# A change to a kernel

A Trainium2 kernel in raw Bass. Each change is traced through the code before it is run; then its result is given, and at the end why.

## The inputs

From the reference program:

~~~python
kernel_name = 'mk_seq_postln_d2_jaxref_r8_6e283b'
~~~

The reference program's inputs, by name, type and shape:

~~~text
L0_attn_hidden_states: float32 [4, 256, 512]
L0_attn_up_w: float32 [128, 512]
L0_attn_gate_w: float32 [128, 512]
L0_attn_local_point: float32 [128]
L0_attn_local_approx_output: float32 [512, 128]
L0_attn_fuse_weight: float32 [512, 128, 6]
L0_attn_discount_factor: float32 [6]
L0_attn_ffn_gate_w: float32 [1248, 512]
L0_attn_ffn_up_w: float32 [1248, 512]
L0_attn_ffn_down_w: float32 [512, 1248]
L0_ffn_w1: float32 [1376, 512]
L0_ffn_w3: float32 [1376, 512]
L0_ffn_w2: float32 [512, 1376]
L0_ffn_lora_A1: float32 [16, 512]
L0_ffn_lora_B1: float32 [1376, 16]
L0_ffn_lora_A3: float32 [16, 512]
L0_ffn_lora_B3: float32 [1376, 16]
L0_ffn_lora_A2: float32 [16, 1376]
L0_ffn_lora_B2: float32 [512, 16]
L1_attn_in_proj_w: float32 [18560, 512]
L1_attn_conv_w: float32 [10240, 1, 4]
L1_attn_conv_b: float32 [10240]
L1_attn_dt_bias: float32 [128]
L1_attn_D: float32 [128]
L1_attn_norm_w: float32 [8192]
L1_attn_out_proj_w: float32 [512, 8192]
L1_ffn_gate_w: float32 [2048, 512]
L1_ffn_gate_scale: float32 [2048, 1]
L1_ffn_up_w: float32 [2048, 512]
L1_ffn_up_scale: float32 [2048, 1]
L1_ffn_down_w: float32 [512, 2048]
L1_ffn_down_scale: float32 [512, 1]
~~~

## The kernel

This version passes the check below. Parts that the changes do not touch are left out, as marked.

~~~python
from contextlib import ExitStack
import numpy as np
import concourse.bass as bass
from concourse import mybir
ALU = mybir.AluOpType
ACT = mybir.ActivationFunctionType
F32 = mybir.dt.float32
F32R = mybir.dt.float32r
BF16 = mybir.dt.bfloat16
P = 128
N = 1024
HALF = 512
D = 512
KT = D // P
TT = N // P
HT = HALF // P
EPS = 1e-5
# ... lines 18 to 30 left out
GROUPS = 8
# ... lines 32 to 34 left out
CHUNK = 128
CHUNKS = N // CHUNK
BATCH = 4
SEQ = N // BATCH
TAPS = 4
UNITS = INTER // P
UPG = UNITS // GROUPS
PAIRS = UPG // 2
# ... lines 43 to 75 left out
class Shared:
    def __init__(self, nc, ctx, consts_f32):
# ... lines 78 to 80 left out
        self.x = ctx.enter_context(nc.sbuf_tensor("x_tokens", [P, TT, D], F32))
        self.xh = ctx.enter_context(nc.sbuf_tensor("xT_hi", [P, KT, N], F32R))
        self.xl = ctx.enter_context(nc.sbuf_tensor("xT_lo", [P, KT, N], F32R))
        self.ident = ctx.enter_context(nc.sbuf_tensor("identity", [P, P], F32))
        self.abs_totals = ctx.enter_context(nc.sbuf_tensor("abs_totals", [P, 3], F32))
        self.bank = [ctx.enter_context(nc.psum_tensor(f"bank{i}", [P, HALF], F32)) for i in range(8)]
        self.ident_dram = consts_f32[:, 0:P]
def keep_busy(pe, sh, out, count):
    for _ in range(count):
        pe.matmul(out[:, 0:P], sh.ident[:, :], sh.ident[:, :], start=True, stop=True)
class HalfNorm:
    def __init__(self, sh, ctx, tag, hf):
        nc = sh.nc
        sem = lambda n: stage_semaphore(nc, ctx, f"{tag}_{n}")
        self.sh, self.hf = sh, hf
# ... lines 96 to 101 left out
        self.summed = sem("summed")
# ... lines 103 to 112 left out
    def stats_of(self, v, t, summed_here=True):
        if summed_here:
            v.wait_ge(self.summed, t + 1)
        v.bn_stats(self.stats[:, t, :], self.x(t)).then_inc(self.stat, 1)
    def spread(self, v):
# ... lines 118 to 121 left out
        v.tensor_scalar(self.std[:, :], self.mv[:, :, 1], EPS, None, ALU.add).then_inc(self.var_ready, 1)
# ... lines 123 to 125 left out
    def invert(self, v):
# ... lines 127 to 129 left out
        v.scalar_tensor_tensor(out=self.shift[:, :], in0=self.mv[:, :, 0], scalar=-1.0, in1=self.rstd[:, :],
                               op0=ALU.mult, op1=ALU.mult).then_inc(self.rstd_ready, 1)
    def scale(self, v, t):
        v.wait_ge(self.rstd_ready, 1)
        v.tensor_scalar(self.x(t), self.x(t), self.mv[:, t, 0:1], self.rstd[:, t:t + 1], ALU.subtract, ALU.mult)\
# ... lines 135 to 139 left out
    def turn(self, pe, k, bank):
        pe.wait_ge(self.normed, HT)
        for t in range(HT):
            mm = pe.transpose(bank[:, P * t:P * (t + 1)], self.x(t)[:, P * k:P * (k + 1)], self.sh.ident[:, :])
        mm.then_inc(self.turned, 1)
# ... lines 145 to 151 left out
class Ahead:
    def __init__(self, nc, ctx):
# ... lines 154 to 163 left out
        self.ones = sb("ones", [P, P])
# ... lines 165 to 201 left out
def feed_forward(nc, sh, kind, w13_dram, w2_dram, tiles, extra, out_dram=None):
# ... lines 203 to 205 left out
        sh.front = Front(nc)
    front = sh.front
    with Stage(nc) as ctx:
        def sb(name, shape, dt=F32):
            return ctx.enter_context(nc.sbuf_tensor(f"{kind}_{name}", shape, dt))
# ... lines 211 to 294 left out
        def _(sp):
            if kind == "A":
# ... lines 297 to 299 left out
                sp.dma_start(sh.x[:, HT:TT, :], A["x"][:, HT:TT, :]).then_inc(x0_in[1], 16)
# ... lines 301 to 386 left out
        def _(v):
            def half_sum(hf):
                for t in range(HT):
# ... lines 390 to 393 left out
                    if kind == "D":
                        if hf:
                            v.wait_ge(norms[0].summed, t + 1)
                        v.tensor_tensor(scaled_out[:, t, :], sh.bank[t][:, :], down_scale[:, :], ALU.mult).then_inc(scaled, 1)
                    else:
                        x = norms[hf].x(t)
                        v.tensor_tensor(x, sh.bank[t][:, :], x, ALU.add).then_inc(norms[hf].summed, 1)
            def norm_begins(hf, n):
                nm, n = in_pass[hf], norm_step(hf, n)
                if nm is None or n is None:
# ... lines 404 to 413 left out
            def norm_ends(hf, n):
                nm, n = in_pass[hf], norm_step(hf, n)
                if nm is not None and n in (0, 1):
                    for t in (2 * n, 2 * n + 1):
                        nm.stats_of(v, t, nm is not early)
                    if n == 1:
                        nm.spread(v)
            def split13(hf, n, par):
# ... lines 422 to 427 left out
                if kind == "D":
# ... lines 429 to 433 left out
                    for i in range(2):
                        v.wait_ge(above_done, n * 2 + (2 * hf * TL + i + 1))
                        ins = v.scalar_tensor_tensor(out=w13h[:, slot, D * i:D * (i + 1)],
                                                     in0=raw13[:, slot, D * i:D * (i + 1)], scalar=nthr[:, i:i + 1],
                                                     in1=above[:, D * i:D * (i + 1)], op0=ALU.is_ge, op1=ALU.add)
                    ins.then_inc(w13_ready, 1)
                else:
                    v.tensor_scalar(w13h[:, slot, :], raw13_at(hf, n, slot), 1.0, None, ALU.mult).then_inc(w13_hi, 1)
            def split2(hf, n, par):
# ... lines 443 to 448 left out
                if kind == "D":
# ... lines 450 to 454 left out
                    v.scalar_tensor_tensor(out=w2h[:, slot, :], in0=raw2[:, slot, :], scalar=nthr[:, 2:3],
                                           in1=above2[:, :], op0=ALU.is_ge, op1=ALU.add).then_inc(w2_ready, 1)
                else:
                    v.tensor_scalar(w2h[:, slot, :], raw2_at(hf, n, slot), 1.0, None, ALU.mult).then_inc(w2_hi, 1)
            def fold13(n, par):
                for i in range(2):
# ... lines 461 to 463 left out
                    v.scalar_tensor_tensor(out=w, in0=sh.bank[4 + 2 * par + i][:, :], scalar=LORA_SCALE, in1=w,
                                           op0=ALU.mult, op1=ALU.add).then_inc(fold_done, 1)
            def fold2(n, par):
# ... lines 467 to 469 left out
                v.scalar_tensor_tensor(out=w, in0=sh.bank[4 + 2 * par][:, :], scalar=LORA_SCALE, in1=w,
                                       op0=ALU.mult, op1=ALU.add).then_inc(fold2_done, 1)
            def hidden(hf, n, par):
# ... lines 473 to 478 left out
                if kind == "D":
                    v.scalar_tensor_tensor(out=hid[:, slot, :], in0=up,
                                           scalar=scales[:, 1, bass.ds(n, 1)],
                                           in1=gated[:, slot, :], op0=ALU.mult, op1=ALU.mult).then_inc(hid_done, 1)
                else:
                    v.tensor_tensor(hid[:, slot, :], up, gated[:, slot, :], ALU.mult).then_inc(hid_done, 1)
# ... lines 485 to 503 left out
            def front_tiles():
                for n in range(2):
# ... lines 506 to 508 left out
                    v.tensor_scalar(w13h[:, n, :], raw13[:, n, :], 1.0, None, ALU.mult).then_inc(front.w13_hi, 1)
# ... lines 510 to 513 left out
                v.tensor_scalar(w2h[:, 0, :], raw2[:, 0, :], 1.0, None, ALU.mult).then_inc(front.w2_hi, 1)
# ... lines 515 to 527 left out
            for hf in range(2):
                if kind == "A":
# ... lines 530 to 537 left out
                    v.scalar_tensor_tensor(out=kept[:, :], in0=delta[:, :], scalar=-KEEP_RADIUS, in1=kept[:, :],
                                           op0=ALU.is_ge, op1=ALU.mult).then_inc(kept_done, 1)
                    v.wait_ge(kept_done, 3 * hf + 2)
                    v.tensor_tensor(kept[:, :], kept[:, :], delta[:, :], ALU.mult).then_inc(kept_done, 1)
# ... lines 542 to 547 left out
                def body(n, par):
# ... lines 549 to 577 left out
                    if kind == "A" and isinstance(n, int) and n == TL - 2:
                        for m in range(1, ORDERS + 1):
                            i = (ORDERS + 1) * hf + m
                            v.wait_ge(term_hi, i + 1)
                            v.scalar_tensor_tensor(out=term_l[:, m, :], in0=term[:, m, :], scalar=fact[:, m - 1:m],
                                                   in1=f32(term_h[:, m, :]), op0=ALU.mult, op1=ALU.subtract)\
# ... lines 584 to 591 left out
                    for i, slot in size_tiles(hf, n, par) if kind == "B" else ():
# ... lines 593 to 595 left out
                        else:
                            v.wait_ge(stat_added, i)
                            v.tensor_tensor(sh.abs_totals[:, :], sh.abs_totals[:, :], stat_sum[:, slot, :], ALU.add)\
# ... lines 599 to 616 left out
        def _(g):
            def half_add(hf, tiles):
                for t in tiles:
                    x = norms[hf].x(t)
                    g.wait_ge(scaled, HT * hf + t + 1)
                    g.tensor_tensor(x, scaled_out[:, t, :], x, ALU.add).then_inc(norms[hf].summed, 1)
# ... lines 623 to 636 left out
            def power_of(hf, m):
# ... lines 638 to 645 left out
                g.tensor_tensor(power[:, m % 2, :], a, b, ALU.mult).then_inc(power_done, 1)
            def term_of(hf, m):
# ... lines 648 to 654 left out
                g.tensor_tensor(term[:, m, :], a, up_s[:, :], ALU.mult).then_inc(term_done, 1)
# ... lines 656 to 695 left out
        def _(a):
# ... lines 697 to 713 left out
            def norm_begins(hf, n):
                nm, n = in_pass[hf], norm_step(hf, n)
                if nm is not None and n in TURNS and not (kind == "D" and hf) and not turns_late(hf):
# ... lines 717 to 722 left out
            def norm_ends(hf, n):
                nm, n = in_pass[hf], norm_step(hf, n)
                if nm is None or n is None:
# ... lines 726 to 808 left out
        def _(pe):
# ... lines 810 to 812 left out
            def gate_up(hf, n, par):
# ... lines 814 to 817 left out
                for i, done in ((0, gate_mm), (1, up_mm)):
                    out = sh.bank[4 + 2 * slot + i][:, :]
                    for k in range(KT):
                        c = slice(D * i + P * k, D * i + P * (k + 1))
                        if kind == "D":
                            for j, x in enumerate(x_at(hf, k)):
                                mm = pe.matmul(out, w13h[:, slot, c], x, start=(k == 0 and j == 0),
                                               stop=(k == KT - 1 and j == 1))
                        else:
                            mm = three_products(pe, out, (w13h[:, slot, c], w13l[:, slot, c]), x_at(hf, k),
                                                k == 0, k == KT - 1)
                    mm.then_inc(done, 1)
            def down(hf, n, par, first, final):
# ... lines 831 to 833 left out
                for t in range(HT):
                    s = slice(P * t, P * (t + 1))
                    if final and t:
                        mm.then_inc(rows_done, 1)
                    if kind == "D":
                        pe.matmul(sh.bank[t][:, :], hidh[:, slot, s], w2h[:, slot, :], start=first, stop=False)
                        mm = pe.matmul(sh.bank[t][:, :], hidl[:, slot, s], w2h[:, slot, :], start=False, stop=final)
                    else:
                        mm = three_products(pe, sh.bank[t][:, :], (hidh[:, slot, s], hidl[:, slot, s]),
                                            (w2h[:, slot, :], w2l[:, slot, :]), first, final)
                mm.then_inc(down_mm, 1)
            def fold_up(n, par):
# ... lines 846 to 848 left out
                for i in range(2):
                    for k in range(KT):
                        mm = pe.matmul(sh.bank[4 + 2 * par + i][:, P * k:P * (k + 1)],
                                       left[:, D * i + P * k:D * i + P * (k + 1)],
                                       right[:, bass.ds(n * P + B_PAD * i, P)], start=True, stop=True)
                    mm.then_inc(fold_mm, 1)
# ... lines 855 to 859 left out
            def x0_turn(hf):
                pe.wait_ge(x0_in[hf], 16)
                for k in range(KT):
                    for t in range(HT):
                        mm = pe.transpose(sh.bank[k][:, P * t:P * (t + 1)],
                                          sh.x[:, HT * hf + t, P * k:P * (k + 1)], sh.ident[:, :])
                    mm.then_inc(x0_turned, 1)
            if kind == "A":
                pe.wait_ge(ident_in, 16)
                keep_busy(pe, sh, sh.bank[4], 8)
# ... lines 870 to 872 left out
            for hf in range(2):
                if kind == "A":
                    if hf:
                        pe.wait_ge(hid_done, TL)
                    for i in range(2):
                        for k in range(KT):
                            c = slice(D * i + P * k, D * i + P * (k + 1))
                            mm = three_products(pe, sh.bank[6 + i][:, :], (tay_h[:, c], tay_l[:, c]), x_at(hf, k),
                                                k == 0, k == KT - 1)
                        mm.then_inc(tay_mm, 1)
                    if hf == 0:
                        x0_turn(1)
                def body(n, par):
# ... lines 886 to 897 left out
                    turns = nm is not None and n in TURNS
# ... lines 899 to 902 left out
                    if not (isinstance(n, int) and n == 0):
                        if isinstance(n, int) and n == 1 and hf:
                            if kind == "D":
                                pe.wait_ge(scaled, HT)
                            else:
                                pe.wait_ge(norms[0].summed, HT)
# ... lines 909 to 920 left out
                if kind == "A":
                    pe.wait_ge(fuse_ready, ORDERS + 1)
                    for m in range(ORDERS + 1):
# ... lines 924 to 929 left out
                        for t in range(HT):
                            s = slice(P * t, P * (t + 1))
                            mm = three_products(pe, sh.bank[t][:, :], (term_h[:, m, s], term_l[:, m, s]),
                                                (fuse_h[:, m, :], fuse_l[:, m, :]), False, False)
                    mm.then_inc(fused, 1)
# ... lines 935 to 938 left out
            if kind == "A":
                pe.wait_ge(fold_done, 4)
                keep_busy(pe, sh, sh.bank[5], 8)
            if kind == "B":
                keep_busy(pe, sh, sh.bank[4], 12)
# ... lines 944 to 949 left out
ROUNDS = 6
# ... lines 951 to 954 left out
ONE0 = 1
# ... lines 956 to 958 left out
class Unit:
    def __init__(self, g, p, j):
        self.g, self.p, self.j = g, p, j
        self.U = g * UPG + p * 2 + j
# ... lines 963 to 982 left out
def state_space(nc, sh, dram):
    ahead = sh.ahead = Ahead(nc, sh.ctx)
    with Stage(nc) as ctx:
        def sb(name, shape, dt=F32):
            return ctx.enter_context(nc.sbuf_tensor(f"C_{name}", shape, dt))
        def sem(name):
            return stage_semaphore(nc, ctx, f"C_{name}")
        norm = HalfNorm(sh, ctx, "CN", 0)
        bank = sh.bank
        cs_rows = nc.dram_tensor("cs_rows", (HEADS, N), F32, kind="Internal").ap()
        first_rows = nc.dram_tensor("first_rows", (HEADS, 3, BATCH, CHUNK), BF16, kind="Internal").ap()
        cb_rows = nc.dram_tensor("cb_rows", (GROUPS, P, 3 * HALF), F32, kind="Internal").ap()
        raw = sb("raw", [P, 2, 2 * D])
        raw_out = sb("raw_out", [P, 2, D])
        par = sb("par", [P, (UNITS + 1) * PAR])
        par_two = sb("par_two", [P, 2, PAR])
        w_hi, w_lo = sb("w_hi", [P, 2, D], F32R), sb("w_lo", [P, 2, D], F32R)
        out_hi, out_lo = sb("out_hi", [P, 2, D], F32R), sb("out_lo", [P, 2, D], F32R)
        acc = sb("acc", [P, N])
        xd = sb("xd", [P, CHUNKS, P])
        xs = sb("xs", [P, 2, N])
        sg = sb("sg", [P, 2, N])
        decay = sb("decay", [P, ROUNDS, HALF])
        cb = sb("cb", [P, 3, HALF])
        yg_hi, yg_lo = sb("yg_hi", [P, 2, N], F32R), sb("yg_lo", [P, 2, N], F32R)
        sq_sum = sb("sq_sum", [P, N])
        group_out = sb("group_out", [P, TT, D])
        dt_t = sb("dt_t", [P, CHUNKS, HEADS])
        cs_t = sb("cs_t", [P, CHUNKS, HEADS + 2])
        end_t = sb("end_t", [P, BATCH, HEADS])
        cs_second = sb("cs_second", [P, 2, 2 * HALF])
        left, right = sb("left", [P, 2, P], BF16), sb("right", [P, 2, HALF], BF16)
        left_rest, right_rest = sb("left_rest", [P, P], BF16), sb("right_rest", [P, BATCH, REST], BF16)
        minus = sb("minus", [P, 2 * P], BF16)
        first_parts = sb("first_parts", [P, 3, HALF], BF16)
        ones = sb("ones", [P, 1])
        dt_par = sb("dt_par", [P, 2])
        dt_bias, neg_a = dt_par[:, 0:1], dt_par[:, 1:2]
        first_count = sb("first_count", [P, 3])
        ms = sb("ms", [P, TT])
        rstd = sb("rstd", [P, TT])
        raw_bc = ahead.first
        consts_raw = sb("consts_raw", [P, P + HALF])
        ident, mask = consts_raw[:, 0:P], consts_raw[:, P:P + HALF]
        quarters = [group_out[:, 2 * i:2 * i + 2, :].rearrange("p a t -> p (a t)") for i in range(4)]
        dtz, dta, dte = quarters[0:3]
        ends, ends_rest = quarters[3][:, 0:HALF], quarters[3][:, HALF:N]
        dts, cs, reset = sq_sum, sg[:, 0, :], sg[:, 1, :]
        bc_acc = (acc[:, :], xd[:, :, :].rearrange("p c q -> p (c q)"))
        names = """consts_in dtw_in dtw_hi dtw_lo dt_mm dt_chain_a dt_chain_v dt_turned dt_moved cs_out parts_out minus_in minus_set masks_set
            ones_set par_in par_copied raw_bc_in0 raw_bc_in1 bc_w_hi bc_w_lo in_bc bc_tap bc_conv bc_silu cb_mm cb_moved
# ... lines 1034 to 1040 stand in the diff
        raw_bc_in, cb_stored = (S.raw_bc_in0, S.raw_bc_in1), (S.cb_stored0, S.cb_stored1)
        def products(pe, out, w_slot, h):
            for k in range(KT):
                c = slice(P * k, P * (k + 1))
                t = slice(HALF * h, HALF * (h + 1))
                mm = three_products(pe, out, (w_hi[:, w_slot, c], w_lo[:, w_slot, c]),
                                    (sh.xh[:, k, t], sh.xl[:, k, t]), k == 0, k == KT - 1)
            return mm
        def par_of(V, n):
            return par[:, bass.ds(V * PAR + n, 1)]
        def half(h):
            return slice(HALF * h, HALF * (h + 1))
        last = Unit(GROUPS, 0, 0)
        OUT_BANK = (0, 1, 4, 5)
        TAIL_BANK = (0, 1, 4, 5, 6, 7, 3, 2)
        MS_BANK = 7
        def ms_bank(u):
            return bank[2 if u is last else MS_BANK]
        def added_before(u):
            if u.group_first:
                return u.g * (UPG - 1) - 1
            if u.after_group_first:
                return u.g * (UPG - 1)
            return u.g * (UPG - 1) + u.p * 2 + (u.j - 2)
        block = ctx.enter_context(nc.Block())
        @block.sync
        def _(sp):
            sp.dma_start(raw_out[:, 0, :], dram["Cdt"]).then_inc(S.dtw_in, 16)
            sp.dma_start(raw_bc[:, 0, :], dram["Cbc"][0, :, :]).then_inc(raw_bc_in[0], 16)
            sp.dma_start(dt_par[:, :], dram["dt_par"]).then_inc(S.consts_in, 16)
            sp.dma_start(raw_bc[:, 1, :], dram["Cbc"][1, :, :]).then_inc(raw_bc_in[1], 16)
            sp.dma_start(consts_raw[:, :], dram["consts"][:, 0:P + HALF]).then_inc(S.consts_in, 16)
            sp.dma_start(raw[:, 0, :], dram["Cxg"][0, :, 0:2 * D]).then_inc(raw_in[0], 16)
            sp.dma_start(par[:, :].rearrange("p (u c) -> p u c", c=PAR),
                         dram["Cxg"][:, :, 2 * D:2 * D + PAR].rearrange("u p c -> p u c")).then_inc(S.par_in, 16)
            def store_cb(g):
                sp.wait_ge(S.cb_moved, 5 * g + 5)
                sp.dma_start(cb_rows[g, :, :], decay[:, 3 * (g % 2):3 * (g % 2) + 3, :].rearrange("p a t -> p (a t)"))\
                  .then_inc(cb_stored[g % 2], 16)
            for g in range(2, GROUPS):
                if g == 4:
                    sp.wait_ge(S.dt_chain_v, DT_V)
                    sp.dma_start(cs_rows, cs).then_inc(S.cs_out, 16)
# ... lines 1084 to 1121 left out
            def load_cb(u):
# ... lines 1123 to 1125 left out
                wait(sp, S.m_done, u.U * ROUNDS)
# ... lines 1127 to 1147 left out
        def conv(v, src, w, sums, h, i, done, base):
# ... lines 1149 to 1151 left out
            v.scalar_tensor_tensor(out=sums[:, :, i:], in0=src[:, :].rearrange("p (b t) -> p b t", b=2)[:, :, 0:SEQ - i],
                                   scalar=w(TAPS - 1 - i), in1=sums[:, :, i:],
                                   op0=ALU.mult, op1=ALU.add).then_inc(done, 1)
        @block.vector
        def _(v):
# ... lines 1157 to 1170 left out
            def move_cb(g):
# ... lines 1172 to 1174 left out
                for bp in range(2):
                    own = lambda t, c: t.rearrange("p (b c l) -> p b c l", b=2, c=2)[:, :, c, :]
                    v.scalar_tensor_tensor(out=own(e[:, bp, :], 0), in0=mask[:, 0:2 * P].rearrange("p (b l) -> p b l", b=2),
                                           scalar=0.0, in1=own(bank[4 + bp][:, :], 0), op0=ALU.is_ge, op1=ALU.mult)\
# ... lines 1179 to 1181 left out
                v.scalar_tensor_tensor(out=e[:, 2, :], in0=mask, scalar=0.0, in1=bank[6][:, :],
                                       op0=ALU.is_ge, op1=ALU.mult).then_inc(S.cb_moved, 1)
            def dt_steps():
# ... lines 1185 to 1188 left out
                v.scalar_tensor_tensor(out=dts[:, :], in0=dtz, scalar=0.0, in1=dte, op0=ALU.max, op1=ALU.add)\
# ... lines 1190 to 1194 left out
                v.tensor_scalar(dta, dts[:, :], neg_a, None, ALU.mult).then_inc(S.dt_chain_v, 1)
                v.wait_ge(S.dt_chain_v, 5)
                v.tensor_tensor_scan(cs, reset, dta, 0.0, ALU.mult, ALU.add).then_inc(S.dt_chain_v, 1)
# ... lines 1198 to 1215 left out
            def y_inside(u, h):
                v.wait_ge(S.y_mm, u.V * 2 + (h + 1))
                s = xs[:, 1 - u.j, half(h)]
                v.scalar_tensor_tensor(out=s, in0=s, scalar=par_of(u.V, SKIP), in1=bank[4 + h][:, :],
                                       op0=ALU.mult, op1=ALU.add).then_inc(S.y_in, 1)
            def y_gated(u, h):
                v.wait_ge(S.y_in, u.V * 2 + (h + 1))
                v.wait_ge(S.g_silu, u.V * 2 + (h + 1))
                s = xs[:, 1 - u.j, half(h)]
                v.tensor_tensor(s, s, sg[:, 1 - u.j, half(h)], ALU.mult).then_inc(S.gated, 1)
            def y_low(V, slot, h):
                v.wait_ge(S.y_in_hi, V * 2 + (h + 1))
                v.scalar_tensor_tensor(out=yg_lo[:, slot, half(h)], in0=xs[:, slot, half(h)],
                                       scalar=par_of(V, NORM_W), in1=f32(yg_hi[:, slot, half(h)]),
                                       op0=ALU.mult, op1=ALU.subtract).then_inc(S.y_ready, 1)
            def out_add(u, k):
# ... lines 1232 to 1235 left out
                if not u.adds_first:
                    v.tensor_tensor(group_out[:, t, :], bank[OUT_BANK[k % 4]][:, :], group_out[:, t, :], ALU.add)\
                     .then_inc(S.out_added, 1)
                    return
                if k == 0:
# ... lines 1241 to 1243 left out
                    elif u.j == 0:
                        v.wait_ge(S.group_done, u.g * HT + ONE0)
                    else:
                        v.wait_ge(S.group_summed, u.g * HT + ONE0)
                v.tensor_copy(group_out[:, t, :], bank[OUT_BANK[k % 4]][:, :]).then_inc(S.out_added, 1)
            def decay_round(u, r):
# ... lines 1250 to 1253 left out
                v.tensor_tensor(e, e, cb[:, r % 2 if r < 4 else 2, :], ALU.mult).then_inc(S.m_done, 1)
# ... lines 1255 to 1266 left out
            def x_steps(u, h):
# ... lines 1268 to 1270 left out
                v.tensor_tensor(xd[:, c, :].rearrange("p c (h q) -> p c h q", h=2),
                                bank[6 + h][:, :].rearrange("p (c h q) -> p c h q", c=4, h=2),
                                dt_t[:, c, bass.ds(u.U * 2, 2)].unsqueeze(3).broadcast_to([P, 4, 2, HEAD_DIM]), ALU.mult)\
                 .then_inc(S.xd_done, 1)
            def mean_square(u, g):
                v.wait_ge(S.ms_mm, g)
                v.wait_ge(S.rstd_done, g - 1 + ONE0)
                v.tensor_scalar(ms[:, :], ms_bank(u)[:, 0:TT], 1.0 / (UPG * P), EPS, ALU.mult, ALU.add)\
                 .then_inc(S.ms_done, 1)
            def group_scale(g):
                v.wait_ge(S.std_done, g)
                v.wait_ge(S.group_done, (g - 1) * HT + ONE0)
                v.wait_ge(S.group_summed, (g - 1) * HT + ONE0)
                v.reciprocal(rstd[:, :], ms[:, :]).then_inc(S.rstd_done, 1)
            def group_add(g, tiles, added):
                v.wait_ge(S.rstd_done, g + ONE0)
                v.wait_ge(S.out_added, added + OUT0)
                for t in tiles:
                    v.scalar_tensor_tensor(out=sh.x[:, t, :], in0=group_out[:, t, :], scalar=rstd[:, t:t + 1],
                                           in1=sh.x[:, t, :], op0=ALU.mult, op1=ALU.add).then_inc(S.group_done, 1)
# ... lines 1291 to 1293 left out
            v.memset(ones[:, :], 1.0).then_inc(S.ones_set, 1)
            v.memset(ahead.ones[:, :], 1.0).then_inc(S.ones_set, 1)
            v.memset(cs_t[:, :, HEADS:], 0.0).then_inc(S.ones_set, 1)
            v.memset(first_count[:, 0:1], 0.0).then_inc(S.out_added, OUT0)
            v.memset(ms[:, :], 0.0).then_inc(S.rstd_done, ONE0)
            v.memset(rstd[:, :], 0.0).then_inc(S.group_done, ONE0)
            v.memset(first_count[:, 1:2], 0.0).then_inc(S.sq_added, ONE0)
            v.memset(first_count[:, 2:3], 0.0).then_inc(S.group_summed, ONE0)
# ... lines 1302 to 1324 left out
            def body(u):
# ... lines 1326 to 1333 left out
                if not u.first:
# ... lines 1335 to 1337 left out
                    if u.group_ended:
                        mean_square(u, g)
# ... lines 1340 to 1350 left out
                decay_round(u, 1)
                if out:
                    out_add(u, 2)
                decay_round(u, 2)
                decay_round(u, 3)
                if out:
                    out_add(u, 3)
                decay_round(u, 4)
                x_steps(u, 0)
                x_steps(u, 1)
                decay_round(u, 5)
            for_units(v, body)
            y_low(last.V - 1, 0, 1)
            for h in range(2):
                y_inside(last, h)
                y_gated(last, h)
            y_low(last.V, 1, 0)
            y_low(last.V, 1, 1)
            def last_add(k):
                t = sh.x[:, k, :]
                v.wait_ge(S.out_mm, (last.U - 2) * 4 + (k + 1))
                if k < HT:
                    v.wait_ge(S.group_done, (GROUPS - 1) * HT + (k + 1) + ONE0)
                else:
                    v.wait_ge(S.group_summed, GROUPS * HT + ONE0 - (TT - 1 - k))
                v.scalar_tensor_tensor(out=t, in0=bank[TAIL_BANK[k]][:, :], scalar=rstd[:, k:k + 1], in1=t,
                                       op0=ALU.mult, op1=ALU.add).then_inc(norm.summed if k < HT else S.second_added, 1)
            def first_quantised():
                v.wait_ge(S.total_mm, 1)
                v.tensor_scalar(ahead.thr[:, 0:3], bank[3][:, 0:3], 1.0 / (D * D_HIDDEN), THRESHOLD, ALU.mult, ALU.mult)\
                 .then_inc(ahead.thr_done, 1)
                v.wait_ge(ahead.thr_done, 1)
                v.tensor_scalar(ahead.nthr[:, 0:3], ahead.thr[:, 0:3], -1.0, None, ALU.mult).then_inc(ahead.thr_done, 1)
                v.wait_ge(ahead.thr_done, 2)
                v.wait_ge(ahead.raw13_in[0], 16)
                for i in range(2):
                    v.tensor_scalar(acc[:, D * i:D * (i + 1)], ahead.raw13[:, 0, D * i:D * (i + 1)],
                                    ahead.thr[:, i:i + 1], 1.0, ALU.is_gt, ALU.subtract).then_inc(ahead.above_done, 1)
                for i in range(2):
                    v.wait_ge(ahead.above_done, i + 1)
                    ins = v.scalar_tensor_tensor(out=ahead.w13h[:, 0, D * i:D * (i + 1)],
                                                 in0=ahead.raw13[:, 0, D * i:D * (i + 1)], scalar=ahead.nthr[:, i:i + 1],
# ... lines 1393 to 1399 stand in the diff
                last_add(k)
                if k:
                    norm.stats_of(v, k - 1)
            norm.stats_of(v, HT - 1)
            norm.spread(v)
# ... lines 1405 to 1414 stand in the diff
                e.wait_ge(hi_done, count)
                e.tensor_tensor(w_lo[:, slot, :], raw_at, f32(w_hi[:, slot, :]), ALU.subtract).then_inc(lo_done, 1)
            def bc_low(i):
                g, s = i // 2, i % 2
                low(S.bc_w_hi, s, raw_bc[:, g % 2, D * s:D * (s + 1)], S.bc_w_lo, i + 1)
            def out_low(V, slot):
                e.wait_ge(S.out_w_hi, V + 1)
                e.tensor_tensor(out_lo[:, slot, :], raw_out[:, slot, :], f32(out_hi[:, slot, :]), ALU.subtract)\
                 .then_inc(S.out_w_lo, 1)
            def squares(u):
# ... lines 1425 to 1432 stand in the diff
                    t = HT + i
                    e.wait_ge(S.group_scaled, (g - 1) * HT + (i + 1))
                    e.tensor_tensor(sh.x[:, t, :], group_out[:, t, :], sh.x[:, t, :], ALU.add).then_inc(S.group_summed, 1)
            e.wait_ge(S.dtw_hi, 1)
            e.tensor_tensor(w_lo[:, 1, :], raw_out[:, 0, :], f32(w_hi[:, 1, :]), ALU.subtract).then_inc(S.dtw_lo, 1)
            bc_low(0)
            e.memset(minus[:, :], -1.0).then_inc(S.minus_set, 1)
            for i in range(1, 2 * GROUPS):
                bc_low(i)
            low(S.x_w_hi, 0, raw[:, 0, 0:D], S.x_w_lo, 1)
            low(S.g_w_hi, 1, raw[:, 0, D:2 * D], S.g_w_lo, 1)
            def body(u):
                U, s = u.U, u.j
                low(S.x_w_hi, 0, raw[:, 1 - s, 0:D], S.x_w_lo, U + 2)
                low(S.g_w_hi, 1, raw[:, 1 - s, D:2 * D], S.g_w_lo, U + 2)
                if not u.first:
                    squares(u)
                if u.j == 1:
                    out_low(u.V, 0)
                    out_low(U, 1)
# ... lines 1453 to 1459 stand in the diff
            def tap(src, sums, h, scale, bias, done):
                a.activation(sums[:, half(h)], src[:, :], ACT.Identity, scale=scale, bias=bias).then_inc(done, 1)
            def bc_tap(i, h):
                g, s = i // 2, i % 2
                at = 2 * D + (TAPS + 1) * s
                a.wait_ge(raw_bc_in[g % 2], 16 * (g // 2) + 16)
                a.wait_ge(S.in_bc, 2 * i + h + 1)
                wait(a, S.bc_silu, 2 * (i - 2) + h + 1)
                tap(bank[2 * s + h], bc_acc[s], h, raw_bc[:, g % 2, at + TAPS - 1:at + TAPS],
                    raw_bc[:, g % 2, at + TAPS:at + TAPS + 1], S.bc_tap)
            def bc_silu(i, h):
                a.wait_ge(S.bc_conv, 6 * i + 3 * h + 3)
                wait(a, S.cb_mm, 2 * (i // 2))
                a.activation(xs[:, i % 2, half(h)], bc_acc[i % 2][:, half(h)], ACT.Silu).then_inc(S.bc_silu, 1)
            a.wait_ge(S.consts_in, 32)
            for h in range(2):
                a.wait_ge(S.dt_mm, h + 1)
                a.activation(dtz[:, half(h)], bank[4 + h][:, :], ACT.Identity, bias=dt_bias).then_inc(S.dt_chain_a, 1)
            a.wait_ge(S.dt_chain_a, 2)
            a.activation(dta, dtz, ACT.Abs).then_inc(S.dt_chain_a, 1)
            a.wait_ge(S.dt_chain_a, 3)
            a.activation(dte, dta, ACT.Exp, scale=-1.0).then_inc(S.dt_chain_a, 1)
            a.wait_ge(S.dt_chain_a, 4)
            a.activation(dte, dte, ACT.Ln, bias=1.0).then_inc(S.dt_chain_a, 1)
            def chunk_ends():
                a.wait_ge(S.dt_chain_v, 6)
                for b in range(BATCH):
                    t = SEQ * b
                    a.activation(ends[:, CHUNK * b:CHUNK * (b + 1)], cs[:, t:t + CHUNK], ACT.Identity, scale=-1.0,
                                 bias=cs[:, t + CHUNK - 1:t + CHUNK]).then_inc(S.dt_chain_a, 1)
            def x_weights(U, slot):
                a.wait_ge(raw_in[slot], (U - slot) * 8 + 16)
                wait(a, S.in_x, U * 2)
                a.activation(w_hi[:, 0, :], raw[:, slot, 0:D], ACT.Copy).then_inc(S.x_w_hi, 1)
            def gate_weights(U, slot):
                wait(a, S.in_g, U * 2)
                a.activation(w_hi[:, 1, :], raw[:, slot, D:2 * D], ACT.Copy).then_inc(S.g_w_hi, 1)
            def out_weights(u, V, slot):
                a.wait_ge(raw_out_in[slot], (V - slot) * 8 + 16)
                if not u.first_pair:
                    a.wait_ge(S.out_added, (u.U - 1) * 4 + OUT0)
                a.activation(out_hi[:, slot, :], raw_out[:, slot, :], ACT.Copy).then_inc(S.out_w_hi, 1)
# ... lines 1502 to 1537 left out
            def x_silu(u, h):
# ... lines 1539 to 1541 left out
                elif not u.first_pair:
                    a.wait_ge(S.y_ready, (u.U - 2) * 2 + (h + 1))
                    a.wait_ge(S.squared, u.U - 1)
# ... lines 1545 to 1547 left out
            def gate_silu(u, h):
                a.wait_ge(S.in_g, u.U * 2 + (h + 1))
                if not u.first_pair:
                    a.wait_ge(S.sq_added, added_before(u) + ONE0)
                    a.wait_ge(S.gated, (u.U - 2) * 2 + (h + 1))
                a.activation(sg[:, u.j, half(h)], bank[2 + h][:, :], ACT.Silu).then_inc(S.g_silu, 1)
            def decay_exp(u):
                for h in range(2):
                    for b in range(BATCH):
# ... lines 1557 to 1562 left out
                        at = HALF * h + P * b
                        a.activation(decay[:, 2 * h + b // 2, SEQ * (b % 2) + CHUNK:SEQ * (b % 2 + 1)],
                                     cs_second[:, u.j, at:at + CHUNK], ACT.Exp,
# ... lines 1566 to 1573 left out
            def root(g):
                a.wait_ge(S.ms_done, g)
                a.activation(ms[:, :], ms[:, :], ACT.Sqrt).then_inc(S.std_done, 1)
            def square(u):
                a.wait_ge(S.gated, u.V * 2 + 2)
                if u.after_group_first:
                    wait(a, S.ms_mm, u.g)
                a.activation(sq_sum[:, :] if u.after_group_first else sg[:, 1 - u.j, :], xs[:, 1 - u.j, :], ACT.Square)\
                 .then_inc(S.squared, 1)
            def group_scaled(u, g):
                a.wait_ge(S.rstd_done, g + ONE0)
                a.wait_ge(S.out_added, (u.U - 2) * 4 + OUT0)
                for t in range(HT, TT):
# ... lines 1587 to 1613 left out
            y_high(last, 0)
            square(last)
            y_high(last, 1)
            root(GROUPS)
            group_scaled(last, GROUPS)
            norm.root(a)
            for t in range(HT // 2, HT):
                norm.scale_shift(a, t)
            for k in range(KT):
                norm.high(a, k, bank[TAIL_BANK[k]])
        @block.tensor
        def _(pe):
# ... lines 1626 to 1631 left out
            def cb_blocks(g):
# ... lines 1633 to 1636 left out
                for b in range(BATCH):
                    t = SEQ * b
                    mm = pe.matmul(bank[4 + b // 2][:, SEQ * (b % 2):SEQ * (b % 2 + 1)], xs[:, 0, t:t + CHUNK],
                                   xs[:, 1, t:t + SEQ], start=True, stop=True)
                mm.then_inc(S.cb_mm, 1)
                for b in range(BATCH):
                    t = SEQ * b + CHUNK
                    mm = pe.matmul(bank[6][:, P * b:P * (b + 1)], xs[:, 0, t:t + CHUNK], xs[:, 1, t:t + CHUNK],
                                   start=True, stop=True)
                mm.then_inc(S.cb_mm, 1)
            def dt_turn(r):
# ... lines 1648 to 1653 left out
                for c in range(4):
                    at = HALF * h + P * c
                    mm = pe.transpose(bank[7][:, P * c:P * (c + 1)], of[:, at:at + P], sh.ident[:, :])
                mm.then_inc(S.dt_turned, 1)
            keep_busy(pe, sh, bank[7], 10)
# ... lines 1659 to 1677 left out
            def in_g(u, h):
# ... lines 1679 to 1682 left out
                else:
                    pe.wait_ge(S.g_silu, u.V * 2 + (h + 1))
                products(pe, bank[2 + h][:, :], 1, h).then_inc(S.in_g, 1)
            def inside(u):
                V = u.V
                pe.wait_ge(S.m_done, V * ROUNDS + ROUNDS)
                pe.wait_ge(S.xd_done, V * 2 + 2)
                for th in range(2):
# ... lines 1691 to 1695 left out
                    for b in (2 * th, 2 * th + 1):
                        at = SEQ * (b % 2)
                        for h in range(2):
                            q = slice(HEAD_DIM * h, HEAD_DIM * (h + 1))
                            pe.matmul(bank[4 + th][q, at:at + SEQ], xd[:, 2 * b, q], decay[:, 2 * h + th, at:at + SEQ],
                                      start=True, stop=False)
                        for h in range(2):
                            q = slice(HEAD_DIM * h, HEAD_DIM * (h + 1))
                            mm = pe.matmul(bank[4 + th][q, at + CHUNK:at + SEQ], xd[:, 2 * b + 1, q],
                                           decay[:, 4 + h, P * b:P * (b + 1)], start=False, stop=True)
                    mm.then_inc(S.y_mm, 1)
            def seg(u, h):
# ... lines 1708 to 1713 left out
                    pe.wait_ge(S.ones_set, 5)
                else:
                    pe.wait_ge(S.xd_done, u.V * 2 + (h + 1))
                if u.group_ended and h == 1:
                    pe.wait_ge(S.ms_done, u.g)
                pe.matmul(bank[6 + h][:, :], left[:, h, :], right[:, h, :], start=True, stop=False)
                pe.matmul(bank[6 + h][:, :].rearrange("p (b l) -> p b l", b=BATCH)[:, :, 0:REST], left_rest[:, :],
                          right_rest[:, :, :], start=False, stop=True).then_inc(S.seg_mm, 1)
            def out_tile(u, k):
                if k == 0:
                    if u.j == 0:
                        pe.wait_ge(S.out_w_lo, u.U)
                        pe.wait_ge(S.y_ready, u.V * 2 + 1)
                    else:
                        pe.wait_ge(S.y_ready, u.U * 2 - 2)
                if u is last:
                    if k == 4:
                        pe.wait_ge(S.y_ready, u.V * 2 + 2)
                        pe.wait_ge(S.xd_done, u.V * 2 + 2)
                    if k < 2:
                        pe.wait_ge(S.out_added, (u.U - 3) * 4 + (k + 1) + OUT0)
                    elif k < 4:
                        pe.wait_ge(S.y_in, u.V * 2 + (k - 1))
                    elif TAIL_BANK[k] == 3:
                        pe.wait_ge(ahead.thr_done, 1)
                    elif TAIL_BANK[k] == 2:
                        pe.wait_ge(S.ms_done, GROUPS)
                elif k < 2:
                    pe.wait_ge(S.conv, u.U * 6 + (3 * k + 3))
                else:
                    pe.wait_ge(S.y_in, u.V * 2 + (k - 1))
                t = 4 * u.j + k
                out = bank[TAIL_BANK[k] if u is last else OUT_BANK[k]]
                for jj in range(2):
                    s = slice(P * t, P * (t + 1))
                    mm = three_products(pe, out[:, :], (yg_hi[:, jj, s], yg_lo[:, jj, s]),
                                        (out_hi[:, jj, :], out_lo[:, jj, :]), jj == 0, jj == 1)
                mm.then_inc(S.out_mm, 1)
            def turn(u, h):
                pe.wait_ge(S.x_silu, u.U * 2 + (h + 1))
                pe.wait_ge(S.decays, u.U * EXPS + (9 + h))
                for c in range(4):
# ... lines 1756 to 1767 stand in the diff
                in_x(u, 1)
                if u.first:
                    cb_blocks(GROUPS - 1)
# ... lines 1771 to 1777 stand in the diff
                        seg(u, 1)
                in_g(u, 0)
                if u.group_ended:
                    seg(u, 1)
                in_g(u, 1)
                if u.first:
                    seg(u, 0)
                    seg(u, 1)
                if not u.first_pair:
                    for k in range(HT):
                        out_tile(u, k)
                turn(u, 0)
                turn(u, 1)
            for_units(pe, body)
# ... lines 1792 to 1806 stand in the diff
    for i, w in enumerate((gate, up)):
        full = np.zeros((tiles * P, D), np.float32)
        full[:w.shape[0]] = w
        out[:, :, i] = full.reshape(tiles, P, KT, P).transpose(0, 3, 2, 1)
    return np.ascontiguousarray(out.reshape(tiles, P, 2 * D))
def _tiles2(down, tiles):
    out = np.zeros((tiles * P, D), np.float32)
    out[:down.shape[1]] = down.T
    return out.reshape(tiles, P, D)
def _turned(w, tiles):
    return np.ascontiguousarray(w.reshape(tiles, P, KT, P).transpose(0, 3, 2, 1).reshape(tiles, P, D))
def _layouts(v):
    a = {}
    pad = lambda w, n: np.concatenate([w, np.zeros((n - w.shape[0],) + w.shape[1:], w.dtype)])
    a["x"] = np.ascontiguousarray(v["L0_attn_hidden_states"].reshape(TT, P, D).transpose(1, 0, 2))
    a["A13"] = _tiles13(v["L0_attn_ffn_gate_w"], v["L0_attn_ffn_up_w"], A_TILES)
    a["A2"] = _tiles2(v["L0_attn_ffn_down_w"], A_TILES)
    a["tay"] = _tiles13(v["L0_attn_up_w"], v["L0_attn_gate_w"], 1)[0]
    a["point"] = v["L0_attn_local_point"].reshape(P, 1)
    a["disc"] = np.ascontiguousarray(np.broadcast_to(v["L0_attn_discount_factor"], (P, ORDERS)))
    a["fuse"] = np.ascontiguousarray(np.concatenate(
        [v["L0_attn_local_approx_output"].T[:, None, :], v["L0_attn_fuse_weight"].transpose(1, 2, 0)], axis=1))
    a["B13"] = _tiles13(v["L0_ffn_w1"], v["L0_ffn_w3"], B_TILES)
    a["B2"] = _tiles2(v["L0_ffn_w2"], B_TILES)
    turned = lambda w: pad(w, B_PAD).T
    def rows(w):
        out = np.zeros((LORA_ROWS, w.shape[1]), np.float32)
        for r in range(3):
            out[32 * r:32 * r + RANK] = w
        return out
    a["left"] = rows(np.concatenate(
        [v["L0_ffn_lora_A1"], v["L0_ffn_lora_A3"], turned(v["L0_ffn_lora_A2"].T)], axis=1))
    a["right"] = rows(np.concatenate(
        [turned(v["L0_ffn_lora_B1"]), turned(v["L0_ffn_lora_B3"]), v["L0_ffn_lora_B2"].T], axis=1))
    a["D13"] = _tiles13(v["L1_ffn_gate_w"], v["L1_ffn_up_w"], D_TILES)
    a["D2"] = _tiles2(v["L1_ffn_down_w"], D_TILES)
    a["scales"] = np.ascontiguousarray(np.stack(
        [v["L1_ffn_gate_scale"].reshape(D_TILES, P), v["L1_ffn_up_scale"].reshape(D_TILES, P)]).transpose(2, 0, 1))
    a["down_scale"] = np.ascontiguousarray(np.broadcast_to(v["L1_ffn_down_scale"].reshape(1, D), (P, D)))
    w = v["L1_attn_in_proj_w"]
    gate, xs, bs, cs, dts = np.split(w, [INTER, 2 * INTER, 2 * INTER + GROUPS * STATE, 2 * INTER + 2 * GROUPS * STATE])
    a["Cdt"] = _turned(dts, 1)[0]
    a["Cout"] = np.ascontiguousarray(v["L1_attn_out_proj_w"].T).reshape(UNITS, P, D)
# ... lines 1850 to 1868 left out
        sh = Shared(nc, ctx, dram["consts"])
# ... lines 1870 to 1886 left out
~~~

## The check

Each version is built for the chip and then run in the instruction-level simulator with its race detector on. The run must end, and the outputs must be finite and agree with the reference within bounds. A version can fail by a data race, a semaphore race, a deadlock, NaN or inf, wrong values, a read of memory that it has not written, or a refusal by the build. The simulator fills memory that was never written with NaN and refuses most reads of bytes that still belong to an earlier tile.

## Change 1, to the kernel above

~~~diff
--- before.py
+++ after.py
@@ -1034,7 +1034,7 @@
             cb_stored0 cb_stored1 cb_in raw_in0 raw_in1 x_w_hi x_w_lo g_w_hi g_w_lo raw_out_in0 raw_out_in1 out_w_hi out_w_lo cs_in0 cs_in1 rows_in seg_mm clamped decays
             in_x in_g tap conv x_silu g_silu m_done x_turned xd_done y_mm y_in gated y_in_hi y_ready
             squared sq_added ms_mm ms_done std_done rstd_done out_mm out_added group_scaled group_done
-            group_summed total_mm second_added""".split()
+            group_summed total_mm second_added ms_first""".split()
         S = type("S", (), {n: sem(n) for n in names})
         raw_in, raw_out_in = (S.raw_in0, S.raw_in1), (S.raw_out_in0, S.raw_out_in1)
         cs_in = (S.cs_in0, S.cs_in1)
@@ -1393,7 +1393,13 @@
                                                  in1=acc[:, D * i:D * (i + 1)], op0=ALU.is_ge, op1=ALU.add)
                 ins.then_inc(ahead.w13_ready, 1)
             first_quantised()
-            mean_square(last, GROUPS)
+            v.wait_ge(S.ms_mm, GROUPS + 1)
+            v.wait_ge(S.rstd_done, GROUPS - 1 + ONE0)
+            v.tensor_scalar(ms[:, :], ms_bank(last)[:, 0:TT], 1.0 / (UPG * P), EPS, ALU.mult, ALU.add)\
+             .then_inc(S.ms_first, 1)
+            v.wait_ge(S.ms_first, 1)
+            v.scalar_tensor_tensor(out=ms[:, :], in0=ms_bank(last)[:, TT:2 * TT], scalar=1.0 / (UPG * P), in1=ms[:, :],
+                                   op0=ALU.mult, op1=ALU.add).then_inc(S.ms_done, 1)
             group_scale(GROUPS)
             group_add(GROUPS, range(0, HT), (last.U - 2) * 4)
             for k in range(HT):
@@ -1405,10 +1411,12 @@
             norm.invert(v)
             for t in range(HT // 2):
                 norm.scale(v, t)
-            for k in range(HT, TT):
-                last_add(k)
+            last_add(HT)
+            last_add(HT + 1)
             for k in range(KT):
                 norm.low(v, k, bank[TAIL_BANK[k]])
+            last_add(HT + 2)
+            last_add(HT + 3)
         @block.gpsimd
         def _(e):
             def low(hi_done, slot, raw_at, lo_done, count):
@@ -1425,8 +1433,7 @@
                 if not u.after_group_first:
                     e.wait_ge(S.squared, u.U)
                     e.wait_ge(S.sq_added, added_before(u) + ONE0)
-                    if u is not last:
-                        e.wait_ge(S.m_done, u.U * ROUNDS + ROUNDS)
+                    e.wait_ge(S.m_done, u.U * ROUNDS + ROUNDS)
                     e.tensor_tensor(sq_sum[:, :], sq_sum[:, :], sg[:, 1 - u.j, :], ALU.add).then_inc(S.sq_added, 1)
             def group_sum(u, g):
                 for i in range(HT):
@@ -1453,7 +1460,7 @@
                 if u.group_left:
                     group_sum(u, u.g)
             for_units(e, body)
-            squares(last)
+            e.wait_ge(norm.summed, HT)
             group_sum(last, GROUPS)
         @block.scalar
         def _(a):
@@ -1756,12 +1763,10 @@
                     t = HALF * h + P * c
                     mm = pe.transpose(bank[6 + h][:, P * c:P * (c + 1)], xs[:, u.j, t:t + P], sh.ident[:, :])
                 mm.then_inc(S.x_turned, 1)
-            def squares_sum(u):
-                pe.wait_ge(S.sq_added, u.g * (UPG - 1) + ONE0)
-                if u is last:
-                    pe.wait_ge(S.g_silu, u.U * 2)
+            def squares_sum(u, squared, at=0):
                 for t in range(TT):
-                    mm = pe.matmul(ms_bank(u)[:, t:t + 1], sq_sum[:, P * t:P * (t + 1)], ones[:, :], start=True, stop=True)
+                    mm = pe.matmul(ms_bank(u)[:, at + t:at + t + 1], squared[:, P * t:P * (t + 1)], ones[:, :],
+                                   start=True, stop=True)
                 mm.then_inc(S.ms_mm, 1)
             def body(u):
                 in_x(u, 0)
@@ -1771,7 +1776,8 @@
                 else:
                     inside(u)
                 if u.group_ended:
-                    squares_sum(u)
+                    pe.wait_ge(S.sq_added, u.g * (UPG - 1) + ONE0)
+                    squares_sum(u, sq_sum)
                 if not u.first:
                     seg(u, 0)
                     if not u.group_ended:
@@ -1792,15 +1798,16 @@
             inside(last)
             pe.wait_ge(S.g_silu, last.U * 2)
             pe.matmul(bank[3][:, 0:3], ahead.ones[:, :], sh.abs_totals[:, :], start=True, stop=True).then_inc(S.total_mm, 1)
-            out_tile(last, 0)
-            out_tile(last, 1)
-            squares_sum(last)
-            for k in range(2, TT):
+            pe.wait_ge(S.sq_added, added_before(last) + ONE0)
+            squares_sum(last, sq_sum)
+            pe.wait_ge(S.squared, last.U)
+            squares_sum(last, sg[:, 1 - last.j, :], TT)
+            for k in range(TT - 2):
                 out_tile(last, k)
-            pe.wait_ge(norm.summed, 1)
-            keep_busy(pe, sh, bank[TAIL_BANK[0]], 12)
             for k in range(KT):
                 norm.turn(pe, k, bank[TAIL_BANK[k]])
+            for k in range(TT - 2, TT):
+                out_tile(last, k)
 DT_V = 10
 def _tiles13(gate, up, tiles):
     out = np.zeros((tiles, P, 2, KT, P), np.float32)
~~~

### Trace

1. The diff, hunk by hunk.
- Names: adds the semaphore `ms_first`.
- Vector tail, first part: `mean_square(last, GROUPS)` becomes two instructions over bank 2, columns 0:8 then 8:16, through `ms`, with `ms_first` and then `ms_done`.
- Vector tail, second part: `last_add(4)`, `last_add(5)`, the four `norm.low`, then `last_add(6)`, `last_add(7)`.
- GpSimd `squares`: the `m_done` wait becomes unconditional.
- GpSimd tail: `squares(last)` gives way to `e.wait_ge(norm.summed, HT)`.
- PE helper: `squares_sum` takes a source and a column offset, and its waits move to its callers.
- PE body: the `sq_added` wait stands before the call.
- PE tail: two `squares_sum` passes (`sq_sum`, then `sg[:, 1]`), tiles 0 to 5, four turns, tiles 6 and 7. `keep_busy` and its `norm.summed` wait go.

2. `ms_first`: the printed names come to about 73 in this stage, with 256 semaphores on the core, of which some are reserved. It is incremented only by the vector `tensor_scalar` and waited on only at 1. Exactly one increment can meet it. Closed.

3. Does the sum still hold every unit of the last group? `square` writes `sq_sum` directly for `after_group_first`; the other UPG-1 units of a group go to `sg` and are added by GpSimd. The last unit, V = U-1, was added by `squares(last)`. Now `sq_sum` lacks just that unit, and the second pass reads it from `sg[:, 1 - last.j, :]` = `sg[:, 1, :]`, where `square(last)` writes it. Column t of pass one plus column t+8 of pass two gives the whole sum. The first instruction makes `a/(UPG*P)+EPS` and the second adds `b/(UPG*P)`. EPS enters once. Correct.

4. Is the wait on `sq_added` strong enough and reachable? With g = GROUPS, p = 0, j = 0, the branch for `group_first` gives `GROUPS*(UPG-1)-1`, plus ONE0 = 1 from the vector memset. Total adds without `squares(last)` are `GROUPS*(UPG-1)-1`, so the wait needs the very last remaining add. The class that sets `group_first` is left out; the removed call used the same function for its own predecessor, and the other branch would give one less, which would not match that predecessor. The printed arithmetic supports the first branch. No printed wait outside the bodies asks for the old final count: the old `squares_sum(last)` wait is gone, and `gate_silu` runs inside the loop only.

5. `sg[:, 1, :]` read by PE: `pe.wait_ge(S.squared, last.U)`. `square(u)` adds one per unit from U = 1, matching the former GpSimd wait `S.squared, u.U`. `square(last)` is the last.U-th increment. It waits `S.gated, u.V*2+2`, so both `y_gated` reads of `sg[:, 1]` precede the overwrite. Nothing printed writes `sg` afterwards. The types are F32 for `sg`, `sq_sum` and `ones`.

6. Can PE now block too early by waiting on `squared` before tiles 0 and 1? Scalar runs `y_high(last, 0)`, then `square(last)`. `square` needs `gated`, which needs `y_inside(last, h)`, which needs `y_mm`; `inside(last)` precedes on PE. The body of `y_high` is left out. Tile 0 waits `y_ready` at V*2+1, produced by `y_low(last.V, 1, 0)`, which needs that same `y_high(last, 0)`, so `y_high(last, 0)` cannot depend on tile 0 of `last` in the passing code. Thus `squared` arrives without any tile of `last`. Closed.

7. Bank 2. Its previous reader is `gate_silu` of unit U-1, h = 0; PE has `pe.wait_ge(S.g_silu, last.U * 2)`. The sixteen matmuls each write one column with `start=True`. The Trainium skill's PSUM page says `first_mm` clears bits over the bank but not data, so columns 0:8 survive the second pass, and nothing accumulates. Vector waits `ms_mm >= GROUPS+1`; PE increments once per pass: GROUPS-1 from the bodies, then GROUPS, then GROUPS+1. PE and Vector therefore do not meet on bank 2. The next writer is tile 7, which waits `ms_done, GROUPS`, attached to the second read. Columns up to 15 fit in 512.

8. `ms`. The earlier reader is the reciprocal, covered by the `rstd_done` wait. The second instruction waits `ms_first` before reading `ms`. Its operands are in0 PSUM and in1 SBUF, so only one PSUM tensor. Scalar `root(GROUPS)` waits `ms_done >= GROUPS`, which now comes only from the second instruction. Good.

9. GpSimd tail. `norm.summed` gets one increment from each `last_add(0..3)`, so 4 = HT is reached and only Vector supplies it. Do those adds depend on GpSimd's tail? They wait `group_done` and `out_mm`. Before them `group_scale(GROUPS)` waits `group_summed` at `(GROUPS-1)*HT+ONE0`, supplied by the body's group sums. No cycle. `group_sum(last)` then waits `group_scaled`, whose Scalar producer passed `rstd_done`, itself after that `group_summed` wait. The earlier Pool writes of `sh.x[:, 4:8]` are thus ordered too. The unconditional `m_done` wait alters nothing, since `squares` is no longer called with `last`.

10. Tiles on PE.
- k = 0, 1: banks 0, 1, `out_added` from Vector's body.
- k = 2, 3: banks 4, 5, `y_in`.
- k = 4, 5: banks 6, 7, behind `xd_done, u.V*2+2` and `y_ready, u.V*2+2`.
- Then turns k = 0..3 into banks 0, 1, 4, 5, waiting `normed >= 4`.
- Then k = 6: bank 3, `thr_done >= 1`, set by the vector read of `bank[3]` in `first_quantised`.
- k = 7: bank 2, step 7.
Do turns overwrite unread tiles? Normalised rows 0..3 follow `last_add(0..3)`, which read exactly banks 0, 1, 4, 5. Without `keep_busy` there is no other write to bank 0, and the removed wait protected only that.

11. Deadlock across the tail. Vector: adds 0 to 3, stats, spread, invert, two scales, add 4 (`out_mm` of tile 4, issued before turns), add 5 (tile 5), lows, adds 6 and 7. The turns wait for two vector scales, which precede add 4, and two `scale_shift` on Scalar, which follow `group_scaled` and `norm.root`. The lows need turns and Scalar highs; neither needs tiles 6 or 7. Adds 6 and 7 need tiles 6 and 7, which follow the turns. The chain runs forward.

12. `group_summed` for late adds: k = 4 needs `GROUPS*4+1-3`, the first tail sum; k = 5 the second; k = 6 the third; k = 7 the fourth. Each sum has written `sh.x[:, k, :]` before its add. `norm` works on tiles 0..3, disjoint from these.

13. Does moving adds 6 and 7 to the stage end expose them? The Stage class is left out. In the old order the last vector instructions were `norm.low` writes, which the next stage reads as `sh.xl`, so the stage end already had to cover a trailing vector write. No printed line in this stage waits on `second_added`. This rests partly on unseen code but raises no fault.

14. No fault was met. The riskiest new access is PE reading `sg[:, 1, :]` and filling columns 8:16 of bank 2 while columns 0:8 are pending; `pe.wait_ge(S.squared, last.U)` and `v.wait_ge(S.ms_mm, GROUPS + 1)` close it. The forecast is a pass, with residual doubt over the left-out `Unit`, `y_high` and Stage lines.

Verdict before the run: it passes the check (chance of passing: 90 in 100).

### Result

The version passed the check. It also gave the right result on a Trainium2 chip.

## Why change 1 passed

A near version failed with a data race:

~~~text
PsumBankConflict: PSUM bank conflict (core 0): DVE READ(bank2) and the earlier PE WRITE(bank2) both use PSUM bank 2, partitions 0-31, and nothing orders them: the earlier instruction is PE instruction #8878 and engine DVE is only synchronized with PE instructions through #8870.
Prior Instruction I-11484 :  PE Matmult out=[dt.float32@bank2_set+15:[[512, 128], [1, 1]]] in=[dt.float32@C_ones_set:[[1, 128], [1, 1]], dt.float32@C_sg_set+1920:[[2048, 128], [1, 128]]] start_tensor_calc=True stop_tensor_calc=True tile_size=(128, 128) tile_position=(0, 0)  update:S[C_ms_mm]++1
[cut]
~~~

From that version to this one:

~~~diff
--- before.py
+++ after.py
@@ -1394,10 +1394,9 @@
                 ins.then_inc(ahead.w13_ready, 1)
             first_quantised()
-            v.wait_ge(S.ms_mm, GROUPS)
+            v.wait_ge(S.ms_mm, GROUPS + 1)
             v.wait_ge(S.rstd_done, GROUPS - 1 + ONE0)
             v.tensor_scalar(ms[:, :], ms_bank(last)[:, 0:TT], 1.0 / (UPG * P), EPS, ALU.mult, ALU.add)\
              .then_inc(S.ms_first, 1)
             v.wait_ge(S.ms_first, 1)
-            v.wait_ge(S.ms_mm, GROUPS + 1)
             v.scalar_tensor_tensor(out=ms[:, :], in0=ms_bank(last)[:, TT:2 * TT], scalar=1.0 / (UPG * P), in1=ms[:, :],
                                    op0=ALU.mult, op1=ALU.add).then_inc(S.ms_done, 1)
~~~

The riskiest place is PSUM bank 2. PE fills columns 0:8 from `sq_sum`, then columns 8:16 from `sg[:, 1 - last.j, :]`, while Vector reads both halves. Each `squares_sum` increments `ms_mm` once, so the tail's passes bring it to GROUPS and then GROUPS + 1. In this version `v.wait_ge(S.ms_mm, GROUPS + 1)` stands before the first read, so Vector touches bank 2 only when both passes are complete. PE's next write there is tile 7, which waits `pe.wait_ge(S.ms_done, GROUPS)`, attached to Vector's second read.

The near version waited only for GROUPS before reading columns 0:8. The message shows the result: a DVE READ of bank2 against PE instruction #8878, a matmul into `bank2_set+15` from `C_sg_set+1920` that updates `C_ms_mm`, with DVE synchronised only through #8870. That write is column 15, the eighth of the second pass; #8870 is eight instructions earlier, the end of the first pass. The columns are disjoint, but the bank and quadrant are shared. The rule comes from the message and from the Trainium skill's PSUM page, which asks for guarding by bank × quadrant, not by address.

The second half's data was protected in both versions, since its own read followed a GROUPS + 1 wait.

The trace in hindsight. The forecast was right. Step 7 decided it: `ms_mm >= GROUPS+1` before the first Vector read of bank 2, and `ms_done` before tile 7. The recount agrees: GROUPS - 1 passes in the bodies, two in the tail; columns 0 to 15.

Step 4 inferred the `group_first` branch although that class is left out; steps 6 and 13 also rested on left-out lines (`y_high`, Stage). The run's pass settles these doubts for the simulator.

Step 10 holds where it says "the removed wait protected only that". The removed `pe.wait_ge(norm.summed, 1)` put `keep_busy`'s write to bank 0 behind `last_add(0)`, the read of bank 0. The turn did not need it in either version, because its own `pe.wait_ge(self.normed, HT)` already puts it behind `last_add(0)`.

To carry over. When one PSUM result is split into two matmul passes in the same bank and quadrant, check that the first read by another engine, even of only the first pass's columns, waits for the last pass, or that the last pass waits for that read.
